# A change to a kernel

A Trainium2 kernel in Tile. Each change is traced through the code before it is run; then its result is given, and at the end why.

## The inputs

The reference program's inputs, by name, type and shape:

~~~text
x: float32 [16, 384, 16, 16]
L0_conv_qk_w: float32 [768, 384]
L0_conv_alpha: float32 [1, 12, 1, 1]
L0_conv_beta: float32 [1, 12, 1, 1]
L0_conv_gamma: float32 [1, 12, 1, 1]
L1_conv_dw_w: float32 [384, 1, 7, 7]
L1_conv_dw_b: float32 [384]
L1_conv_ln_g: float32 [384]
L1_conv_ln_b: float32 [384]
L1_conv_w1: float32 [384, 1536]
L1_conv_b1: float32 [1536]
L1_conv_grn_g: float32 [1536]
L1_conv_grn_b: float32 [1536]
L1_conv_w2: float32 [1536, 384]
L1_conv_b2: float32 [384]
L2_conv_fusion_w: float32 [384, 768]
L2_conv_fusion_b: float32 [384]
L2_conv_ln_w: float32 [384]
L2_conv_ln_b: float32 [384]
L3_conv_bn1_w: float32 [384]
L3_conv_bn1_b: float32 [384]
L3_conv_bn1_m: float32 [384]
L3_conv_bn1_v: float32 [384]
L3_conv_cw1: float32 [384, 384]
L3_conv_cb1: float32 [384]
L3_conv_dw: float32 [384, 1, 3, 3]
L3_conv_db: float32 [384]
L3_conv_bn2_w: float32 [384]
L3_conv_bn2_b: float32 [384]
L3_conv_bn2_m: float32 [384]
L3_conv_bn2_v: float32 [384]
L3_conv_cw2: float32 [384, 384]
L3_conv_cb2: float32 [384]
L3_conv_qkv_w: float32 [1152, 384]
L3_conv_proj_w: float32 [384, 384]
L3_conv_proj_b: float32 [384]
L3_conv_ln_w: float32 [384]
L3_conv_ln_b: float32 [384]
L3_conv_mlp_w1: float32 [384, 1536]
L3_conv_mlp_b1: float32 [1536]
L3_conv_mlp_w2: float32 [1536, 384]
L3_conv_mlp_b2: float32 [384]
~~~

## The kernel

This version passes the check below. Parts that the changes do not touch are left out, as marked.

~~~python
from contextlib import ExitStack
import concourse.bass as bass
import concourse.tile as tile
from concourse import mybir
from concourse.bass import ts
from concourse.masks import make_identity
from concourse._compat import with_exitstack
F32 = mybir.dt.float32
AF = mybir.ActivationFunctionType
ALU = mybir.AluOpType
AX = mybir.AxisListType
PSUM = bass.MemoryType.PSUM
P = 128
C = 384
NC = C // P
NB = 2
NF = 8
HW = 16
S = HW * HW
N = NF * S
HD = 32
NPAIR = C // (2 * HD)
FF = 4 * C
NFC = FF // P
BLK = 512
NBLK = N // BLK
NIP = NBLK
NQC = N // P
FIRST = NBLK * NQC // 2 + 12
TURNS = (
    (0, ((0, 0), (0, 1), (0, 2), (0, 3),)),
    (1, ((0, 0),)),
    (0, ((1, 0),)),
    (1, ((0, 1),)),
    (0, ((1, 1), (1, 3), (1, 2),)),
    (1, ((0, 3), (1, 3), (1, 1), (0, 2), (1, 0), (1, 2),)),
)
AFTER = ('x4', 0, 1)
RANK = {
    "mid": ((-31.5, 12.6, 13.4, 26.4), (47.9, 35.9, 5.0, 27.6)),
    "l1": ((44.4, 45.7, 42.4, 2.5), (44.0, 2.7, 67.3, 28.3)),
    "l3c": ((24.3, 27.1, 86.1, -2.6), (119.2, 77.8, 21.7, 84.0)),
    "conv": 105.6,
}
SLACK = 0.16
JUNK = 2
ADDS = ((4, 4, 4, 4), (4, 4, 4, 4))
XB, YB, SB = 12, 2, 22
TB = BLK // P
RB = 2 * HW
HD3 = 48
MOST = 1e18
NJ = 4
PJ = 2 * HD3
NZ = PJ + 2
_VECS = [
# ... lines 57 to 64 left out
_WIDE = ["L1_b1", "L1_grn_g", "L1_grn_b", "L3_mlp_b1"]
_COL, _NCOL = {}, 0
# ... lines 67 to 73 left out
    def __init__(self, tc, engine):
        self.tc, self.engine, self.last = tc, engine, None
    def __getattr__(self, name):
        make = getattr(self.engine, name)
        def pinned(*args, **kw):
            self.last = self.tc.keep_in_program_order(make(*args, **kw))
            return self.last
        return pinned
LAG = {"PE": 0.2, "ACT": 0.14, "DVE": 0.12}
class Op:
    def __init__(self, engine, length, after=(), takes=(), gives=(), makes=None, lag=None, table=None):
        self.engine, self.length, self.after = engine, length, after
        self.lag = LAG.get(engine, 0.0) if lag is None else lag
        self.takes, self.gives, self.makes, self.table = takes, gives, makes, table
        self.ready = None
class Plan:
    def __init__(self, room):
        self.room = {tag: [0.0] * n for tag, n in room.items()}
        self.free_at = {e: 0.0 for e in ("PE", "ACT", "DVE", "SP")}
        self.made, self.table = {}, None
    def start(self, op):
        at = self.free_at.get(op.engine, 0.0)
# ... lines 96 to 109 left out
        at = self.start(op)
# ... lines 111 to 122 left out
        self.table = op.table or self.table
    def level(self, later):
        at = max(self.free_at.values())
        self.free_at = {e: at + later.get(e, 0.0) for e in self.free_at}
    def mark(self, key):
        self.made[key] = Op(None, 0.0, lag=0.0)
        self.made[key].ready = 0.0
    def step(self, task):
        if task.head is None or self.start(task.head) is None:
            return False
        self.run(task.head)
        task.advance()
        return True
    def holds(self, task, tag):
        return task.head is not None and not any(t == tag for t, _ in task.head.takes)
    def all(self, tasks, slack):
        while True:
            starts = []
            for t in tasks:
                at = None if t.head is None else self.start(t.head)
                if at is not None:
                    starts.append((at, t.rank, t))
            if not starts:
                assert all(t.head is None for t in tasks), [t.name for t in tasks if t.head]
                return
            first = min(starts, key=lambda s: s[:2])[0] + slack
            self.step(min((s for s in starts if s[0] <= first), key=lambda s: (s[1], s[0]))[2])
class Task:
    def __init__(self, name, rank, ops):
        self.name, self.rank, self.ops = name, rank, ops
        self.head = next(ops, None)
    def advance(self):
        self.head = next(self.ops, None)
def channel_means(dve, pool, X, cols, b):
    parts = pool.tile([P, NC, NBLK], F32, tag="parts", name=f"parts_{b}")
    gm = pool.tile([P, NC], F32, tag="gm", name=f"gm_{b}")
    def part(n):
        dve.tensor_reduce(parts[:, :, n], X[b][n], AX.X, ALU.add)
    def whole():
        dve.tensor_reduce(gm, parts, AX.X, ALU.add)
        dve.scalar_tensor_tensor(gm, gm, -1.0 / N, cols("gamma"), ALU.mult, ALU.mult)
    return gm, [*(lambda n=n: part(n) for n in range(NBLK)), whole]
def attention_general(tc, X, L0, block, col, cols, ident, first_loads):
    nc = tc.nc
    with ExitStack() as actx:
        wqp = actx.enter_context(tc.tile_pool(name="wqp", bufs=1))
        wqk_sb = wqp.tile([P, NC, 2, C], F32, name="wqk_sb")
        first_loads(wqk_sb)
        vp = actx.enter_context(tc.tile_pool(name="vp", bufs=NQC))
        qkp = actx.enter_context(tc.tile_pool(name="qkp", bufs=2))
        ep = actx.enter_context(tc.tile_pool(name="ep", bufs=2))
        np_ = actx.enter_context(tc.tile_pool(name="np", bufs=4))
        sp = actx.enter_context(tc.tile_pool(name="sp", bufs=2))
        ps1 = actx.enter_context(tc.tile_pool(name="ps1", bufs=2, space=PSUM))
        ps2 = actx.enter_context(tc.tile_pool(name="ps2", bufs=2, space=PSUM))
        psa = actx.enter_context(tc.tile_pool(name="psa", bufs=2, space=PSUM))
        def bank(name):
            return ps1.tile([P, BLK], F32, tag="bank", name=name)
        for b in range(NB):
            V = []
            for t in range(NQC):
# ... lines 184 to 188 left out
                v = vp.tile([P, NPAIR, 3, HD], F32, tag="v", name=f"v_{b}_{t}")
# ... lines 190 to 200 left out
            for pr in range(NPAIR):
                g, half = pr // 2, pr % 2
                q = qkp.tile([P, N], F32, tag="q", name=f"q_{b}_{pr}")
                k = qkp.tile([P, N], F32, tag="k", name=f"k_{b}_{pr}")
                for n in range(NBLK):
                    pp = bank(f"qk_{b}_{pr}_{n}")
                    for w in range(2):
                        for c in range(NC):
                            nc.tensor.matmul(
                                pp[ts(w, 2 * HD), :],
                                wqk_sb[:, c, w, ts(pr, 2 * HD)],
                                X[b][n][:, c, :],
# ... lines 213 to 228 left out
                mx = sp.tile([P, 2 * NQC, NBLK], F32, tag="mx", name=f"mx_{b}_{pr}")
# ... lines 230 to 240 left out
                nm = sp.tile([P, 2 * NQC], F32, tag="nm", name=f"nm_{b}_{pr}")
# ... lines 242 to 244 left out
                nmT = sp.tile([2 * NQC, P], F32, tag="nmT", name=f"nmT_{b}_{pr}")
# ... lines 246 to 253 left out
                for n in range(NBLK):
                    av = psa.tile([P, BLK], F32, tag="av", name=f"av_{b}_{pr}_{n}")
                    for t in range(NQC):
                        st = ps2.tile([P, 2, BLK], F32, tag="st", name=f"st_{b}_{pr}_{n}_{t}")
# ... lines 258 to 266 left out
                        e = ep.tile([P, 2, BLK], F32, tag="e", name=f"e_{b}_{pr}_{n}_{t}")
# ... lines 268 to 276 left out
                    if half == 0:
                        va[n] = np_.tile([P, BLK], F32, tag="va", name=f"va_{b}_{g}_{n}")
                        dn[n] = np_.tile([P, BLK], F32, tag="dn", name=f"dn_{b}_{g}_{n}")
# ... lines 280 to 283 left out
                    if half == 1:
                        xg = np_.tile([P, BLK], F32, tag="xg", name=f"xg_{b}_{g}_{n}", bufs=1)
# ... lines 286 to 292 left out
                        nc.vector.reciprocal(dn[n], dn[n])
                        nc.vector.tensor_tensor(va[n], va[n], dn[n], ALU.mult)
                        nc.vector.scalar_tensor_tensor(
                            L0[b][n][:, g, :], va[n], col("beta", g), xg, ALU.mult, ALU.add
                        )
def attention(tc, X, L0, block, small, col, cols, ident, ones, load_qk, banks, fill, bound):
    nc = tc.nc
    pe, act, dve = (InOrder(tc, e) for e in (nc.tensor, nc.scalar, nc.vector))
    units = [(b, g) for b in range(NB) for g in range(NC)]
    with ExitStack() as actx:
        pool = lambda name, bufs, **kw: actx.enter_context(tc.tile_pool(name=name, bufs=bufs, **kw))
        wqk_sb = pool("wqp", 1).tile([P, NC, 2, C], F32, name="wqk_sb")
        load_qk(wqk_sb)
        ep = pool("ep", 8)
        sp = pool("sp", 4)
        op = pool("op", 2)
        pst = pool("pst", 3, space=PSUM)
        pacc = pool("pacc", 1, space=PSUM)
        def bank2(name):
            return pst.tile([P, 2, BLK], F32, tag="st", name=name)
        banks.append(lambda name: bank2(name)[:, 0, :])
        fill(-1)
        def projections(b, g):
            made = {w: [None] * NBLK for w in "qkv"}
            u = b * NC + g
            def qk(j, n):
                w = "qk"[j]
                pp = bank2(f"p{w}_{u}_{n}")
                for c in range(NC):
                    pe.matmul(
                        pp[:, 0, :],
                        wqk_sb[:, c, j, ts(g, P)],
                        X[b][n][:, c, :],
                        start=(c == 0),
                        stop=(c == NC - 1),
                    )
                o = made[w][n] = small(f"{w}_{u}_{n}")
                (act.copy if j == 0 else dve.tensor_copy)(o, pp[:, 0, :])
                return 2.7 - 0.6 * j
            def values(n):
                pp = bank2(f"pv_{u}_{n}")
                for t in range(TB):
                    pe.transpose(pp[:, 0, ts(t, P)], X[b][n][:, g, ts(t, P)], ident)
                o = made["v"][n] = small(f"v_{u}_{n}")
                act.copy(o, pp[:, 0, :])
                return 0.5
            step = lambda f, *a: lambda: f(*a)
            early = [step(qk, 1, 0), step(qk, 0, 0), step(values, 0)]
            early += [step(qk, 1, 1), step(qk, 1, 2), step(values, 1)]
            early += [step(qk, 1, 3), step(values, 2), step(values, 3)]
            late = [step(qk, 0, n) for n in range(1, NBLK)]
            return made, early, late
        due = {}
        def unit(u, made, gm):
# ... lines 347 to 350 left out
            def scores(n, t):
                es = []
                for i in range(2):
                    es.append(ep.tile([P, 2, BLK], F32, tag="e", name=f"e_{u}_{n}_{t}_{i}"))
# ... lines 355 to 367 left out
            def weighted(n, t, es):
                if t == 0:
                    acc["av"] = pacc.tile([P, BLK], F32, tag="av", name=f"av_{u}_{n}")
# ... lines 371 to 379 left out
                for i in range(2):
                    if at == 0:
                        sums[i] = es[i]
                    elif at == 1:
                        s = sp.tile([P, 2, BLK], F32, tag="s", name=f"s_{u}_{n}_{t}_{i}")
# ... lines 385 to 399 left out
                if t == NQC - 1:
                    va = op.tile([P, BLK], F32, tag="va", name=f"va_{u}_{n}")
                    act.activation(va, acc["av"], AF.Copy, scale=1.0)
                    xg = op.tile([P, BLK], F32, tag="xg", name=f"xg_{u}_{n}")
# ... lines 404 to 407 left out
            def weights(n, t, summed, at):
                if t == adds[n] - 1 and at.start == 0:
                    acc["dn"] = pacc.tile([P, BLK], F32, tag="dn", name=f"dn_{u}_{n}")
                for h in range(4):
                    pe.matmul(
                        acc["dn"][HD * h : HD * (h + 1), at],
                        ones[:, :HD],
                        summed[h // 2][:, h % 2, at],
                        start=(t == adds[n] - 1 and at.start == 0),
                        stop=(t == NQC - 1),
                    )
            def finish(n, va, xg):
# ... lines 420 to 422 left out
                r = op.tile([P, BLK], F32, tag="r", name=f"r_{u}_{n}")
                act.activation(r, acc["dn"], AF.Identity, accum_out=bound[:, 0, k : k + 1])
                def invert(i):
                    dve.reciprocal(r[:, ts(i, P)], r[:, ts(i, P)])
                def scale():
                    junk = op.tile([P, BLK], F32, tag="junk", name=f"junk_{u}_{n}", bufs=1)
                    act.activation(junk, r, AF.Identity, accum_out=bound[:, 1, k : k + 1])
                    dve.tensor_tensor(va, va, r, ALU.mult)
                def put():
                    dve.scalar_tensor_tensor(
                        L0[b][n][:, g, :], va, col("beta", g), xg, ALU.mult, ALU.add
                    )
# ... lines 435 to 439 left out
        for b, (_, steps) in enumerate(means):
            for i, s in enumerate(steps):
                due[b * NC * NBLK * NQC - 36 * b + 3 * i] = [s]
        made, early, late_steps = projections(*units[0])
        for s in early:
            s()
        before = None
        for u, (b, g) in enumerate(units):
# ... lines 448 to 452 left out
            for n in range(NBLK):
                for t in range(NQC):
# ... lines 455 to 459 left out
                    if t in (0, 4, 8) and steps:
                        added = steps.pop(0)()
                    fill((u * NBLK + n) * NQC + t, added)
            assert not steps
        before()
        while due:
# ... lines 466 to 469 left out
def conv_seq_kernel(
    ctx: ExitStack,
    tc: tile.TileContext,
    x: bass.AP,
    wqk: bass.AP,
    vecs: bass.AP,
    w1: bass.AP,
    w2: bass.AP,
    fusion_wT: bass.AP,
    cw1T: bass.AP,
# ... lines 480 to 487 left out
):
    nc = tc.nc
    fast = unsafe is not None
    const = ctx.enter_context(tc.tile_pool(name="const", bufs=1))
    blocks = ctx.enter_context(tc.tile_pool(name="blocks", bufs=XB))
    def block(name, tag="x"):
        return blocks.tile([P, NC, BLK], F32, tag=tag, name=name, bufs=XB if tag == "x" else YB)
    X = {b: [block(f"x_{b}_{n}") for n in range(NBLK)] for b in range(NB)}
    vec = const.tile([P, _NCOL], F32, name="vec")
    mk = const.tile([P, NZ + PJ], F32, name="mk")
    def load_x(b, n):
        nc.sync.dma_start(X[b][n], x[:, b, ts(n, BLK)].rearrange("(c p) n -> p c n", p=P))
    def load_qk(t, groups=range(NC)):
        for g in groups:
            for j in range(2):
                nc.sync.dma_start(
                    t[:, :, j, ts(g, P)], wqk[:, j, ts(g, P)].rearrange("(c p) o -> p c o", p=P)
                )
    def first_loads(t):
        load_qk(t, [0])
        for n in range(NBLK):
            load_x(0, n)
        load_qk(t, range(1, NC))
        nc.sync.dma_start(mk, masks)
        for n in range(NBLK):
            load_x(1, n)
    nc.scalar.dma_start(vec, vecs)
    ident = const.tile([P, P], F32, name="ident")
    make_identity(nc, ident)
    ones = const.tile([P, P], F32, name="ones")
    nc.vector.memset(ones, 1.0)
    def col(name, c, k=0):
        at, n = _COL[name]
        return vec[:, at + c * n + k : at + c * n + k + 1]
    def cols(name, n=NC):
        at, _ = _COL[name]
        return vec[:, at : at + n]
    def constant(value, name):
        t = const.tile([P, 1], F32, name=name)
        nc.vector.memset(t, value)
        return t
    eps6, eps5 = constant(1e-6, "eps6"), constant(1e-5, "eps5")
    minus1, half1 = constant(-1.0, "minus1"), constant(0.5, "half1")
    bn = []
    for k, bias in (("L3_bn1_", None), ("L3_bn2_", "L3_db")):
        sc = const.tile([P, NC], F32, name=f"sc_{k}")
        sh = const.tile([P, NC], F32, name=f"sh_{k}")
# ... lines 535 to 545 left out
    dw3 = const.tile([P, NC, 9], F32, name="dw3")
# ... lines 547 to 552 left out
    fb = const.tile([P, NC], F32, name="fb")
    cb1 = const.tile([P, NC], F32, name="cb1")
    bound = const.tile([P, 2, NB * NC * NBLK], F32, name="bound")
    pe, act, dve = (InOrder(tc, e) for e in (nc.tensor, nc.scalar, nc.vector))
    banks = []
    pools = {}
    def open_pool(name, bufs, **kw):
        pools[name] = ctx.enter_context(tc.tile_pool(name=name, bufs=bufs, **kw))
    def small(name):
        return pools["s"].tile([P, BLK], F32, tag="s", name=name)
    def mm(name):
        return banks[-1](name)
    def load(pool, name, src, shape, pn=P):
        t = pools[pool].tile([P, *shape], F32, tag=pool, name=name)
        nc.sync.dma_start(t[:pn], src.rearrange("(k p) o -> p k o", p=pn))
        return t
    def vector(n, **kw):
        return Op("DVE", 0.07 + 0.00104 * n, **kw)
    def fused(n, **kw):
        return Op("DVE", 0.13 + 0.00104 * n, **kw)
    def scalar(n, columns=0, **kw):
        return Op("ACT", 0.04 + 0.00086 * n + 0.1 * columns, **kw)
    def tensor(n, **kw):
        return Op("PE", 0.00168 * n, **kw)
    plan = Plan({"s": SB, "mm": 8, "x": XB - 2 * NBLK, "y": YB, "wa": NC, "wb": NC})
    L0 = {b: [None] * NBLK for b in range(NB)}
    Y, W = {}, {}
    FG = FF // NC
    NG = FG // P
    def weights(pool, w, k, first):
        yield Op("SP", 2.5, takes=[(pool, 1)], makes=(pool, first, k), lag=0.0 if pool == "wa" and first + k == 0 else 3.0)
        W[pool, first, k] = (
            load(pool, f"{pool}_{first}_{k}", w[:, ts(k, FG)], (NC, FG))
            if pool == "wa"
            else load(pool, f"{pool}_{first}_{k}", w[ts(k, FG), :], (NG, C))
        )
    def middle_weights():
# ... lines 590 to 597 left out
        for k in range(3):
            yield Op("SP", 2.0, makes=("qkv", k), lag=3.0)
            W["qkv"].append(load("wm", f"qkv_{k}", qkv_wT[:, ts(k, C)], (NC, C)))
        yield Op("SP", 2.0, makes="pw", lag=3.0)
        W["pw"] = load("wp", "pw", proj_wT, (NJ, C), pn=PJ)
    def fusion_bias():
        yield tensor(NC, takes=[("mm", 1)])
        pm = mm("pm")
        pe.matmul(pm[:, :NC], ones, cols("L2_fusion_b"), start=True, stop=True)
        fm = pools["tiny"].tile([P, 1], F32, tag="fm1", name="fm1")
        yield vector(NC, gives=[("mm", 1)])
        dve.tensor_reduce(fm, pm[:, :NC], AX.X, ALU.add)
        yield vector(NC)
        dve.scalar_tensor_tensor(
            fb, fm.to_broadcast([P, NC]), -1.0 / C, cols("L2_fusion_b"), ALU.mult, ALU.add
        )
    def prepare():
        for k in range(2):
            fw = pools["tiny"].tile([P, NC], F32, tag="fm", name=f"fm_{k}")
# ... lines 617 to 635 left out
        yield vector(NC, gives=[("mm", 1)])
# ... lines 637 to 641 left out
    def safety():
        yield vector(2 * NB * NC * NBLK, after=[("hid", 0, 1, 0)])
        top = pools["tiny"].tile([P, 1], F32, tag="top", name="top")
        dve.tensor_reduce(top, bound, AX.XY, ALU.max)
        yield tensor(P, takes=[("mm", 1)])
        pt = mm("pt")
        pe.transpose(pt[:1, :P], top, ident)
        yield vector(P, gives=[("mm", 1)])
        flag = pools["tiny"].tile([1, 1], F32, tag="flag", name="flag")
# ... lines 651 to 654 left out
        dve.tensor_copy(unsafe, flag)
    def depthwise(y, src, weight, bias, taps, last, **kw):
        r = taps // 2
        s3, y3 = (t.rearrange("p (h w) -> p h w", w=RB) for t in (src, y))
        prev = scalar(BLK, 2, **kw)
        yield prev
        act.activation(y, src, AF.Identity, scale=weight(r * taps + r), bias=bias)
# ... lines 662 to 679 left out
    def together(*parts):
        parts = [[next(p), p] for p in parts]
        while parts:
            for p in list(parts):
                yield p[0]
                p[0] = next(p[1], None)
                if p[0] is None:
                    parts.remove(p)
    def convolutions():
        todo = [[(0, 0, 0), (0, 1, 0)], [(0, 0, 1), (0, 0, 2)], [(0, 1, 1), (0, 1, 2)]]
        todo += [[(b, i, c) for c in range(NC)] for b in range(NB) for i in range(NBLK)][YB:]
        for chunks in todo:
            for b, i, c in chunks:
                if c == 0:
                    tag = "y" if b == 0 or i < YB else "x"
                    after = [] if tag == "y" else [AFTER]
                    yield Op(None, 0.0, after=after, takes=[(tag, 1)], lag=0.0)
                    Y[b, i] = block(f"y_{b}_{i}", tag)
            yield from together(
                *(
                    depthwise(
                        Y[b, i][:, c, :],
                        L0[b][i][:, c, :],
                        lambda k, c=c: col("L1_dw_w", c, k),
                        col("L1_dw_b", c),
                        7,
                        ("y", b, i, c),
                        after=[("l0", b, i, c)],
                    )
                    for b, i, c in chunks
                )
            )
    def paired(t):
        return t.rearrange("p (s f) -> p s f", f=2)
    def wide(t):
        return t.unsqueeze(1).to_broadcast([P, NC, BLK])
# ... lines 716 to 723 left out
        m = tensor(BLK, after=[a], takes=[("mm", 1)])
        yield m
        su = mm(f"su_{name}")
        pe.matmul(su, ones, s[0], start=True, stop=True)
# ... lines 728 to 731 left out
    def scaled(d, eps, name, after, s=None):
# ... lines 733 to 744 left out
        m = tensor(BLK, after=[a], takes=[("mm", 1)])
        yield m
        sv = mm(f"sv_{name}")
        pe.matmul(sv, ones, s[0], start=True, stop=True)
# ... lines 749 to 758 left out
    def affine(d, w, b, after):
        made = []
        for c in range(NC):
            made.append(scalar(BLK, 2, after=[after]))
            yield made[c]
            act.activation(
                d[:, c, :], d[:, c, :], AF.Identity, scale=col(w, c), bias=col(b, c)
            )
        return made
    def hidden(d, first, bias, name, after, turn, done, last, extra=None):
        hid, made = [], []
        for f in range(NFC):
# ... lines 771 to 796 left out
        return hid, made
    def second(hid, first, name, ready, last, before=None):
        po = []
        for f in range(NFC):
# ... lines 801 to 820 left out
    def layer1(b, i):
        n = f"l1_{b}_{i}"
        at, before, last = turns[b, i, 0]
# ... lines 824 to 827 left out
        gx = pools["tiny"].tile([P, 2, NFC], F32, tag="gx", name=f"gx_{n}")
        squares = []
        def norms(f, h):
            for k in range(2):
                sq = Op("ACT", 0.43 + 0.13 * (k == 0))
                yield sq
                junk = pools["tiny"].tile([P, S], F32, tag="junk", name=f"junk_{n}_{f}_{k}", bufs=JUNK)
                act.activation(
                    junk, paired(h)[:, :, k], AF.Square, accum_out=gx[:, k, f : f + 1]
                )
            squares.append(sq)
        hid, _ = yield from hidden(
            y, at, "L1_b1", n, ds, before, ("hid", b, i, 0), last, norms
        )
# ... lines 842 to 846 left out
        gs = pools["tiny"].tile([P, 2], F32, tag="gs", name=f"gs_{n}")
        dve.tensor_reduce(gs, gx, AX.X, ALU.add)
        m = tensor(120, after=[a], takes=[("mm", 1)])
# ... lines 850 to 854 left out
        gm = pools["tiny"].tile([P, 2], F32, tag="gmean", name=f"gmean_{n}")
# ... lines 856 to 887 left out
    def centred_later(n, b, i):
        a = Op(None, 0.0, after=[("y", b, i, c) for c in range(NC)], lag=0.0)
        yield a
        return (yield from centred(Y[b, i], Y[b, i], n, [a]))
    def sobel(xv, t, ex, ey, after):
        rows = lambda t: t.rearrange("p c (h w) -> p (c h) w", w=RB)
        xs, tr = rows(xv), rows(t)
# ... lines 895 to 941 left out
        xv = L0[b][i]
# ... lines 943 to 975 left out
    def layer3a(b, i):
# ... lines 977 to 982 left out
            m = tensor(NC * BLK, after=[a], takes=[("mm", 1)])
# ... lines 984 to 1010 left out
        for c in range(NC):
# ... lines 1012 to 1027 left out
            dve.scalar_tensor_tensor(xv, pd, col("L3_cb2", c), xv, ALU.add, ALU.add)
    def phi(o, t, s, pn, m):
        s = s[:pn, : t.shape[-1]]
        a = scalar(t.shape[-1], 1, after=[m], gives=[("mm", 1)])
        yield a
        act.activation(s, t, AF.Square, bias=minus1[:pn])
        a = scalar(t.shape[-1], 1, after=[a], table="exp")
        yield a
        act.activation(o, s, AF.Exp, scale=-0.5, bias=half1[:pn])
        return a
    def layer3b(b, i):
        n = f"l3b_{b}_{i}"
        xv = L0[b][i]
# ... lines 1041 to 1044 left out
        kvs, sums = [], []
        for k in range(2):
            kps, vts, waits = [], [], []
            for half in range(2):
# ... lines 1049 to 1054 left out
                    made.append(tensor(NC * C, after=[a], takes=[("mm", 1)]))
# ... lines 1056 to 1078 left out
                waits += [e, c]
            m = tensor(8 * 101, after=waits, takes=[("mm", 1)])
            yield m
            pkv = mm(f"pkv_{n}_{k}").rearrange("p (j e) -> p j e", j=NJ)
            for j in range(NJ):
                for half in range(2):
                    pe.matmul(
                        pkv[:PJ, j, :NZ],
                        kps[half][:, ts(j, PJ)],
                        vts[half][:, j, :NZ],
                        start=(half == 0),
                        stop=(half == 1),
                    )
            sums.append(vector(NJ * NZ, after=[m], gives=[("mm", 1)]))
            yield sums[-1]
            kv = small(f"kv_{n}_{k}").rearrange("p (j e) -> p j e", j=NJ)
            nc.gpsimd.memset(kv[:PJ, :, NZ:], 0.0)
            dve.tensor_tensor(
                kv[:PJ, :, :NZ],
                pkv[:PJ, :, :NZ],
                mk[:PJ, :NZ].unsqueeze(1).to_broadcast([PJ, NJ, NZ]),
                ALU.mult,
            )
            kvs.append(kv)
        qp, queries = [], []
        for j in range(NJ):
            m = tensor(NC * BLK, takes=[("mm", 1)])
            yield m
            pq = mm(f"pq_{n}_{j}")
            for c in range(NC):
                pe.matmul(
                    pq[:PJ],
                    W["qkv"][0][:, c, ts(j, PJ)],
                    xv[:, c, :],
                    start=(c == 0),
                    stop=(c == NC - 1),
                )
            qp.append(small(f"qp_{n}_{j}"))
            queries.append((yield from phi(qp[j][:PJ], pq[:PJ], qp[j], PJ, m)))
        m = tensor(2 * 300, after=[*sums, *queries], takes=[("mm", 1)])
        yield m
        pz = mm(f"pz_{n}")
        for k in range(2):
            for j in range(NJ):
                pe.matmul(
                    paired(pz[ts(j, HD), :])[:, :, k],
                    kvs[k][:PJ, j, PJ:],
                    paired(qp[j])[:PJ, :, k],
                    start=True,
                    stop=True,
                )
        a = scalar(BLK, 1, after=[m], gives=[("mm", 1)])
        yield a
        z = small(f"z_{n}")
        act.activation(z, pz, AF.Identity, bias=eps6)
        a = Op("DVE", 3.27, after=[a])
        yield a
        dve.reciprocal(z, z)
        m = tensor(600, after=[a], takes=[("mm", NJ)])
        yield m
        zb = [mm(f"zb_{n}_{j}") for j in range(NJ)]
        for j in range(NJ):
            pe.matmul(zb[j][:PJ], mk[ts(j, HD), NZ:], z[ts(j, HD), :], start=True, stop=True)
        ao = []
        for j in range(NJ):
            a = scalar(BLK, after=[m], gives=[("mm", 1)])
            yield a
            zs = small(f"zs_{n}_{j}")
            act.copy(zs[:PJ], zb[j][:PJ])
            p = tensor(2 * 260, takes=[("mm", 1)])
            yield p
            pn = mm(f"pn_{n}_{j}")
            for k in range(2):
                pe.matmul(
                    paired(pn[:PJ])[:, :, k],
                    kvs[k][:PJ, j, :PJ],
                    paired(qp[j])[:PJ, :, k],
                    start=True,
                    stop=True,
                )
            a = vector(BLK, after=[a, p], gives=[("mm", 1)])
            yield a
            dve.tensor_tensor(qp[j][:PJ], pn[:PJ], zs[:PJ], ALU.mult)
            ao.append(a)
        for c in range(NC):
            m = tensor(
                NJ * BLK, after=ao, takes=[("mm", 1)], gives=[("s", 9)] if c == NC - 1 else []
            )
            yield m
            pp = mm(f"pp_{n}_{c}")
            for j in range(NJ):
                pe.matmul(
                    pp, W["pw"][:PJ, j, ts(c, P)], qp[j][:PJ], start=(j == 0), stop=(j == NJ - 1)
                )
            yield fused(
                BLK, after=[m], gives=[("mm", 1)], makes=("x4", b, i) if c == NC - 1 else None
            )
            xc = xv[:, c, :]
# ... lines 1177 to 1185 left out
        at, before, last = turns[b, i, 1]
# ... lines 1187 to 1204 left out
    turns, before = {}, None
    for at, (k, group) in enumerate(TURNS):
        for b, i in group:
            turns[b, i, k] = (at, before, (b, i) == group[-1])
            before = ("hid", b, i, k)
    bias = Task("bias", 0, fusion_bias())
    conv = Task("conv", RANK["conv"], convolutions())
    def rank(kind, b, i):
        return RANK[kind][b][i]
    def chain(*parts):
        for p in parts:
            yield from p
    tasks = []
    for b in range(NB):
# ... lines 1219 to 1223 left out
    if fast:
        open_pool("s", SB)
        open_pool("tiny", 2)
        room = 0.0
        def fill(t, added=0.0):
            nonlocal room
            if t < 0:
                while plan.step(bias):
                    pass
                return
            if t % NQC == 9 and t > NQC:
                u, i = divmod(t // NQC - 1, NBLK)
                plan.mark(("l0", u // NC, i, u % NC))
            room = min(3.0, room + 2.2 + added - 2.28 * (t % 4 != 1) - 0.8 * (2 < t % NQC < 9))
            if NC * NBLK * NQC - 36 < t <= NC * NBLK * NQC - 21 and t % 3 == 0:
                room -= 1.7
            if ("y", 0, 0, NC - 1) in plan.made and t % 4 == 1 and plan.holds(lead, "wa"):
                room -= lead.head.length if lead.head.engine == "DVE" else 0.0
                plan.step(lead)
            while t >= FIRST and room > 0 and ("y", 0, YB - 1, NC - 1) not in plan.made:
                if not plan.step(conv):
                    break
                room -= 0.56
        attention(
            tc, X, L0, block, small, col, cols, ident, ones, first_loads, banks, fill, bound
        )
    else:
        attention_general(tc, X, L0, block, col, cols, ident, first_loads)
        open_pool("s", SB)
        open_pool("tiny", 2)
    open_pool("wa", NC, reuse_waits="tile")
    open_pool("wb", NC, reuse_waits="tile")
    open_pool("wm", 7, reuse_waits="tile")
    open_pool("wp", 1, reuse_waits="tile")
    open_pool("mm", 8, space=PSUM, reuse_waits="tile")
    banks[:] = [lambda name: pools["mm"].tile([P, BLK], F32, tag="mm", name=name)]
# ... lines 1260 to 1267 left out
    mlps = [(w1, w2), (mlp_w1, mlp_w2)]
    def mlp_weights(pool, which):
        return Task(
            f"{pool}_{which[0]}",
            0,
            chain(
                *(
                    weights(pool, mlps[TURNS[s][0]][pool == "wb"], k, s)
                    for s in which
                    for k in range(NC)
                )
            ),
        )
# ... lines 1281 to 1286 left out
_OUT = ((NB, NIP, C, BLK), "float32")
def _layout(i):
    import numpy as np
    def rows(v):
        return np.ascontiguousarray(v)
    a = {}
    x = np.asarray(i["x"]).reshape(NB, NIP, 2, C, HW, HW)
    a["x"] = rows(x.transpose(3, 0, 1, 4, 5, 2)).reshape(C, NB, N)
    a["wqk"] = rows(np.asarray(i["L0_conv_qk_w"]).T).reshape(C, 2, C)
    def perch(name):
        v = np.asarray(i[name])
        if name in ("L0_conv_alpha", "L0_conv_beta", "L0_conv_gamma"):
            v = np.repeat(v.reshape(-1), HD)
        v = v.reshape(-1, P, v.size // (NFC * P if v.size == FF else C))
        return v.transpose(1, 0, 2).reshape(P, -1)
# ... lines 1302 to 1309 left out
    a["w2"] = rows(i["L1_conv_w2"])
    a["fusion_wT"] = rows(np.asarray(i["L2_conv_fusion_w"]).T)
    a["cw1T"] = rows(np.asarray(i["L3_conv_cw1"]).T)
    a["cw2T"] = rows(np.asarray(i["L3_conv_cw2"]).T)
    a["qkv_wT"] = rows(np.asarray(i["L3_conv_qkv_w"]).T)
    a["proj_wT"] = rows(np.asarray(i["L3_conv_proj_w"]).T)
    a["mlp_w1"] = rows(i["L3_conv_mlp_w1"])
    a["mlp_w2"] = rows(i["L3_conv_mlp_w2"])
    heads = np.kron(np.eye(2, dtype=np.float32), np.ones((HD3, 1), np.float32))
    a["masks"] = np.zeros((P, NZ + PJ), np.float32)
    a["masks"][:PJ, :NZ] = np.concatenate([heads @ heads.T, heads], axis=1)
    for j in range(NJ):
        a["masks"][HD * j : HD * j + 2, NZ:] = heads.T
    return a
def kernel(**inputs):
    import numpy as np
    import concourse.bacc as bacc
    from concourse.bass_utils import run_bass_kernel_spmd
    nc = bacc.Bacc("TRN2", target_bir_lowering=False, num_devices=1)
    arrays, args = {}, []
    for name, a in _layout(inputs).items():
        arrays[f"in_{name}_dram"] = a
        args.append(
            nc.dram_tensor(
                f"in_{name}_dram", a.shape, mybir.dt.from_np(a.dtype), kind="ExternalInput"
            ).ap()
        )
    shape, dtype = _OUT
    args.append(
        nc.dram_tensor(
            "out_0_dram", shape, mybir.dt.from_np(np.dtype(dtype)), kind="ExternalOutput"
        ).ap()
    )
    with tile.TileContext(nc) as tc:
        with tc.tile_pool(name="choice", bufs=1) as pool:
            unsafe = pool.tile([1, 1], mybir.dt.int32, name="unsafe")
            conv_seq_kernel(tc, *args, unsafe)
            taken = nc.values_load(unsafe[:1, :1], min_val=0, max_val=1)
            with tc.If(taken > 0):
                conv_seq_kernel(tc, *args, None)
    r = run_bass_kernel_spmd(nc, [arrays], core_ids=[0])
    got = np.asarray(r.results[0]["out_0_dram"])
    got = got.reshape(NB, NIP, C, HW, HW, 2).transpose(0, 1, 5, 2, 3, 4)
    return np.ascontiguousarray(got).reshape(NB * NF, C, HW, HW)
~~~

## The check

Each version is built for the chip and then run in the instruction-level simulator with its race detector on. The run must end, and the outputs must be finite and agree with the reference within bounds. A version can fail by a data race, a semaphore race, a deadlock, NaN or inf, wrong values, a read of memory that it has not written, or a refusal by the build. The simulator fills memory that was never written with NaN and refuses most reads of bytes that still belong to an earlier tile. Tile gives a tile its slot at its first write; tiles of one tag take their slots in the order in which the code first writes them, while other ready work may be reordered; a deadlock over slots is found when the kernel is built.

## Change 1, to the kernel above

~~~diff
--- before.py
+++ after.py
@@ -26,23 +26,17 @@
 NBLK = N // BLK
 NIP = NBLK
 NQC = N // P
+SLOTS = ((0, 4, 8), (0, 4), (0, 4), (0,))
 FIRST = NBLK * NQC // 2 + 12
 TURNS = (
-    (0, ((0, 0), (0, 1), (0, 2), (0, 3),)),
-    (1, ((0, 0),)),
-    (0, ((1, 0),)),
-    (1, ((0, 1),)),
-    (0, ((1, 1), (1, 3), (1, 2),)),
-    (1, ((0, 3), (1, 3), (1, 1), (0, 2), (1, 0), (1, 2),)),
+    (0, ((0, 0), (0, 1), (0, 2), (0, 3))),
+    (1, ((0, 0), (0, 1), (0, 2), (0, 3))),
+    (0, ((1, 0), (1, 1), (1, 2), (1, 3))),
+    (1, ((1, 0), (1, 1), (1, 2), (1, 3))),
 )
-AFTER = ('x4', 0, 1)
-RANK = {
-    "mid": ((-31.5, 12.6, 13.4, 26.4), (47.9, 35.9, 5.0, 27.6)),
-    "l1": ((44.4, 45.7, 42.4, 2.5), (44.0, 2.7, 67.3, 28.3)),
-    "l3c": ((24.3, 27.1, 86.1, -2.6), (119.2, 77.8, 21.7, 84.0)),
-    "conv": 105.6,
-}
-SLACK = 0.16
+AFTER = ("x4", 0, NBLK - 1)
+RANK = {"mid": 10, "l1": 20, "l3c": 30, "conv": 90}
+SLACK = 0.2
 JUNK = 2
 ADDS = ((4, 4, 4, 4), (4, 4, 4, 4))
 XB, YB, SB = 12, 2, 22
@@ -52,7 +46,8 @@
 MOST = 1e18
 NJ = 4
 PJ = 2 * HD3
-NZ = PJ + 2
+NZ = PJ + 2 * NJ
+MK = PJ + NJ * 2 * NJ
 _VECS = [
     ("alpha", 1), ("beta", 1), ("gamma", 1),
     ("L1_dw_w", 49), ("L1_dw_b", 1), ("L1_ln_g", 1), ("L1_ln_b", 1), ("L1_b2", 1),
@@ -166,7 +161,7 @@
     nc = tc.nc
     with ExitStack() as actx:
         wqp = actx.enter_context(tc.tile_pool(name="wqp", bufs=1))
-        wqk_sb = wqp.tile([P, NC, 2, C], F32, name="wqk_sb")
+        wqk_sb = wqp.tile([P, NC, 2, NC, P], F32, name="wqk_sb")
         first_loads(wqk_sb)
         vp = actx.enter_context(tc.tile_pool(name="vp", bufs=NQC))
         qkp = actx.enter_context(tc.tile_pool(name="qkp", bufs=2))
@@ -208,7 +203,7 @@
                         for c in range(NC):
                             nc.tensor.matmul(
                                 pp[ts(w, 2 * HD), :],
-                                wqk_sb[:, c, w, ts(pr, 2 * HD)],
+                                wqk_sb[:, g, w, c, ts(half, 2 * HD)],
                                 X[b][n][:, c, :],
                                 start=(c == 0),
                                 stop=(c == NC - 1),
@@ -295,13 +290,13 @@
                         nc.vector.scalar_tensor_tensor(
                             L0[b][n][:, g, :], va[n], col("beta", g), xg, ALU.mult, ALU.add
                         )
-def attention(tc, X, L0, block, small, col, cols, ident, ones, load_qk, banks, fill, bound):
+def attention(tc, X, xt, L0, block, small, col, cols, ones, load_qk, banks, fill, bound):
     nc = tc.nc
     pe, act, dve = (InOrder(tc, e) for e in (nc.tensor, nc.scalar, nc.vector))
     units = [(b, g) for b in range(NB) for g in range(NC)]
     with ExitStack() as actx:
         pool = lambda name, bufs, **kw: actx.enter_context(tc.tile_pool(name=name, bufs=bufs, **kw))
-        wqk_sb = pool("wqp", 1).tile([P, NC, 2, C], F32, name="wqk_sb")
+        wqk_sb = pool("wqp", 1).tile([P, NC, 2, NC, P], F32, name="wqk_sb")
         load_qk(wqk_sb)
         ep = pool("ep", 8)
         sp = pool("sp", 4)
@@ -321,7 +316,7 @@
                 for c in range(NC):
                     pe.matmul(
                         pp[:, 0, :],
-                        wqk_sb[:, c, j, ts(g, P)],
+                        wqk_sb[:, g, j, c, :],
                         X[b][n][:, c, :],
                         start=(c == 0),
                         stop=(c == NC - 1),
@@ -330,16 +325,13 @@
                 (act.copy if j == 0 else dve.tensor_copy)(o, pp[:, 0, :])
                 return 2.7 - 0.6 * j
             def values(n):
-                pp = bank2(f"pv_{u}_{n}")
-                for t in range(TB):
-                    pe.transpose(pp[:, 0, ts(t, P)], X[b][n][:, g, ts(t, P)], ident)
                 o = made["v"][n] = small(f"v_{u}_{n}")
-                act.copy(o, pp[:, 0, :])
-                return 0.5
+                nc.sync.dma_start(o, xt[b, g, n])
+            def key(n):
+                values(n)
+                return qk(1, n)
             step = lambda f, *a: lambda: f(*a)
-            early = [step(qk, 1, 0), step(qk, 0, 0), step(values, 0)]
-            early += [step(qk, 1, 1), step(qk, 1, 2), step(values, 1)]
-            early += [step(qk, 1, 3), step(values, 2), step(values, 3)]
+            early = [step(key, 0), step(qk, 0, 0)] + [step(key, n) for n in range(1, NBLK)]
             late = [step(qk, 0, n) for n in range(1, NBLK)]
             return made, early, late
         due = {}
@@ -457,8 +449,8 @@
                     if before:
                         before()
                     before = lambda f=weighted, a=(n, t, es): f(*a)
-                    if t in (0, 4, 8) and steps:
-                        added = steps.pop(0)()
+                    if t in SLOTS[n]:
+                        added = steps.pop(0)() if steps else 0.0
                     fill((u * NBLK + n) * NQC + t, added)
             assert not steps
         before()
@@ -471,6 +463,7 @@
     ctx: ExitStack,
     tc: tile.TileContext,
     x: bass.AP,
+    xt: bass.AP,
     wqk: bass.AP,
     vecs: bass.AP,
     w1: bass.AP,
@@ -494,15 +487,12 @@
         return blocks.tile([P, NC, BLK], F32, tag=tag, name=name, bufs=XB if tag == "x" else YB)
     X = {b: [block(f"x_{b}_{n}") for n in range(NBLK)] for b in range(NB)}
     vec = const.tile([P, _NCOL], F32, name="vec")
-    mk = const.tile([P, NZ + PJ], F32, name="mk")
+    mk = const.tile([P, MK + C], F32, name="mk")
     def load_x(b, n):
-        nc.sync.dma_start(X[b][n], x[:, b, ts(n, BLK)].rearrange("(c p) n -> p c n", p=P))
+        nc.sync.dma_start(X[b][n], x[b, n])
     def load_qk(t, groups=range(NC)):
         for g in groups:
-            for j in range(2):
-                nc.sync.dma_start(
-                    t[:, :, j, ts(g, P)], wqk[:, j, ts(g, P)].rearrange("(c p) o -> p c o", p=P)
-                )
+            nc.sync.dma_start(t[:, g], wqk[g])
     def first_loads(t):
         load_qk(t, [0])
         for n in range(NBLK):
@@ -599,7 +589,7 @@
             yield Op("SP", 2.0, makes=("qkv", k), lag=3.0)
             W["qkv"].append(load("wm", f"qkv_{k}", qkv_wT[:, ts(k, C)], (NC, C)))
         yield Op("SP", 2.0, makes="pw", lag=3.0)
-        W["pw"] = load("wp", "pw", proj_wT, (NJ, C), pn=PJ)
+        W["pw"] = load("wp", "pw", proj_wT, (NC, C))
     def fusion_bias():
         yield tensor(NC, takes=[("mm", 1)])
         pm = mm("pm")
@@ -1089,86 +1079,115 @@
                         start=(half == 0),
                         stop=(half == 1),
                     )
-            sums.append(vector(NJ * NZ, after=[m], gives=[("mm", 1)]))
+            sums.append(vector(NJ * NZ + 70, after=[m], gives=[("mm", 1)]))
             yield sums[-1]
             kv = small(f"kv_{n}_{k}").rearrange("p (j e) -> p j e", j=NJ)
             nc.gpsimd.memset(kv[:PJ, :, NZ:], 0.0)
             dve.tensor_tensor(
-                kv[:PJ, :, :NZ],
-                pkv[:PJ, :, :NZ],
-                mk[:PJ, :NZ].unsqueeze(1).to_broadcast([PJ, NJ, NZ]),
+                kv[:PJ, :, :PJ],
+                pkv[:PJ, :, :PJ],
+                mk[:PJ, :PJ].unsqueeze(1).to_broadcast([PJ, NJ, PJ]),
+                ALU.mult,
+            )
+            dve.tensor_tensor(
+                kv[:PJ, :, PJ:NZ],
+                pkv[:PJ, :, PJ:NZ],
+                mk[:PJ, PJ:MK].rearrange("p (j e) -> p j e", j=NJ),
                 ALU.mult,
             )
             kvs.append(kv)
         qp, queries = [], []
-        for j in range(NJ):
+        for c in range(NC):
             m = tensor(NC * BLK, takes=[("mm", 1)])
             yield m
-            pq = mm(f"pq_{n}_{j}")
-            for c in range(NC):
+            pq = mm(f"pq_{n}_{c}")
+            for k in range(NC):
                 pe.matmul(
-                    pq[:PJ],
-                    W["qkv"][0][:, c, ts(j, PJ)],
-                    xv[:, c, :],
-                    start=(c == 0),
-                    stop=(c == NC - 1),
-                )
-            qp.append(small(f"qp_{n}_{j}"))
-            queries.append((yield from phi(qp[j][:PJ], pq[:PJ], qp[j], PJ, m)))
-        m = tensor(2 * 300, after=[*sums, *queries], takes=[("mm", 1)])
+                    pq,
+                    W["qkv"][0][:, k, ts(c, P)],
+                    xv[:, k, :],
+                    start=(k == 0),
+                    stop=(k == NC - 1),
+                )
+            a = scalar(BLK, 1, after=[m], gives=[("mm", 1)])
+            yield a
+            qp.append(small(f"qp_{n}_{c}"))
+            act.activation(qp[c], pq, AF.Square, bias=minus1)
+            if c == 0:
+                rest = small(f"qp_{n}_{NC}")
+            for o, rows in ((qp[c], slice(PJ)), (rest[ts(c, HD)], slice(PJ, P))):
+                e = scalar(BLK, 1, after=[a], table="exp")
+                yield e
+                act.activation(
+                    o[rows] if rows.start is None else o,
+                    qp[c][rows],
+                    AF.Exp,
+                    scale=-0.5,
+                    bias=half1[rows],
+                )
+                queries.append(e)
+        qp.append(rest)
+        m = tensor(4 * 270, after=[*sums, *queries], takes=[("mm", 1)])
         yield m
         pz = mm(f"pz_{n}")
         for k in range(2):
-            for j in range(NJ):
-                pe.matmul(
-                    paired(pz[ts(j, HD), :])[:, :, k],
-                    kvs[k][:PJ, j, PJ:],
-                    paired(qp[j])[:PJ, :, k],
-                    start=True,
-                    stop=True,
-                )
+            for last in range(2):
+                for c in range(NC):
+                    j = NC if last else c
+                    pe.matmul(
+                        paired(pz[ts(c, HD)])[:, :, k],
+                        kvs[k][:PJ, j, PJ:],
+                        paired(qp[j])[:PJ, :, k],
+                        start=not last,
+                        stop=bool(last),
+                    )
         a = scalar(BLK, 1, after=[m], gives=[("mm", 1)])
         yield a
         z = small(f"z_{n}")
-        act.activation(z, pz, AF.Identity, bias=eps6)
+        act.activation(z[:PJ], pz[:PJ], AF.Identity, bias=eps6[:PJ])
         a = Op("DVE", 3.27, after=[a])
         yield a
-        dve.reciprocal(z, z)
-        m = tensor(600, after=[a], takes=[("mm", NJ)])
+        dve.reciprocal(z[:PJ], z[:PJ])
+        m = tensor(600, after=[a], takes=[("mm", NC)])
         yield m
-        zb = [mm(f"zb_{n}_{j}") for j in range(NJ)]
-        for j in range(NJ):
-            pe.matmul(zb[j][:PJ], mk[ts(j, HD), NZ:], z[ts(j, HD), :], start=True, stop=True)
+        zb = [mm(f"zb_{n}_{c}") for c in range(NC)]
+        for c in range(NC):
+            pe.matmul(
+                zb[c], mk[ts(c, HD), MK + c * P : MK + (c + 1) * P], z[ts(c, HD)],
+                start=True, stop=True,
+            )
         ao = []
-        for j in range(NJ):
+        for c in range(NC):
             a = scalar(BLK, after=[m], gives=[("mm", 1)])
             yield a
-            zs = small(f"zs_{n}_{j}")
-            act.copy(zs[:PJ], zb[j][:PJ])
+            zs = small(f"zs_{n}_{c}")
+            act.copy(zs, zb[c])
             p = tensor(2 * 260, takes=[("mm", 1)])
             yield p
-            pn = mm(f"pn_{n}_{j}")
+            pn = mm(f"pn_{n}_{c}")
             for k in range(2):
-                pe.matmul(
-                    paired(pn[:PJ])[:, :, k],
-                    kvs[k][:PJ, j, :PJ],
-                    paired(qp[j])[:PJ, :, k],
-                    start=True,
-                    stop=True,
-                )
+                for r in range(4):
+                    j, at = (c, r) if r < NC else (NC, c)
+                    pe.matmul(
+                        paired(pn[ts(r, HD)])[:, :, k],
+                        kvs[k][:PJ, j, ts(at, HD)],
+                        paired(qp[j])[:PJ, :, k],
+                        start=True,
+                        stop=True,
+                    )
             a = vector(BLK, after=[a, p], gives=[("mm", 1)])
             yield a
-            dve.tensor_tensor(qp[j][:PJ], pn[:PJ], zs[:PJ], ALU.mult)
+            dve.tensor_tensor(qp[c], pn, zs, ALU.mult)
             ao.append(a)
         for c in range(NC):
             m = tensor(
-                NJ * BLK, after=ao, takes=[("mm", 1)], gives=[("s", 9)] if c == NC - 1 else []
+                NC * BLK, after=ao, takes=[("mm", 1)], gives=[("s", 9)] if c == NC - 1 else []
             )
             yield m
             pp = mm(f"pp_{n}_{c}")
-            for j in range(NJ):
+            for k in range(NC):
                 pe.matmul(
-                    pp, W["pw"][:PJ, j, ts(c, P)], qp[j][:PJ], start=(j == 0), stop=(j == NJ - 1)
+                    pp, W["pw"][:, k, ts(c, P)], qp[k], start=(k == 0), stop=(k == NC - 1)
                 )
             yield fused(
                 BLK, after=[m], gives=[("mm", 1)], makes=("x4", b, i) if c == NC - 1 else None
@@ -1210,7 +1229,7 @@
     bias = Task("bias", 0, fusion_bias())
     conv = Task("conv", RANK["conv"], convolutions())
     def rank(kind, b, i):
-        return RANK[kind][b][i]
+        return RANK.get((kind, b, i), RANK[kind])
     def chain(*parts):
         for p in parts:
             yield from p
@@ -1245,7 +1264,7 @@
                     break
                 room -= 0.56
         attention(
-            tc, X, L0, block, small, col, cols, ident, ones, first_loads, banks, fill, bound
+            tc, X, xt, L0, block, small, col, cols, ones, first_loads, banks, fill, bound
         )
     else:
         attention_general(tc, X, L0, block, col, cols, ident, first_loads)
@@ -1290,9 +1309,13 @@
     def rows(v):
         return np.ascontiguousarray(v)
     a = {}
-    x = np.asarray(i["x"]).reshape(NB, NIP, 2, C, HW, HW)
-    a["x"] = rows(x.transpose(3, 0, 1, 4, 5, 2)).reshape(C, NB, N)
-    a["wqk"] = rows(np.asarray(i["L0_conv_qk_w"]).T).reshape(C, 2, C)
+    x = np.asarray(i["x"]).reshape(NB, NIP, 2, NC, P, HW, HW)
+    x = x.transpose(0, 1, 4, 3, 5, 6, 2).reshape(NB, NBLK, P, NC, BLK)
+    a["x"] = rows(x)
+    x = x.reshape(NB, NBLK, P, NC, TB, P).transpose(0, 3, 1, 5, 4, 2)
+    a["xt"] = rows(x).reshape(NB, NC, NBLK, P, BLK)
+    w = np.asarray(i["L0_conv_qk_w"]).reshape(2, NC, P, NC, P)
+    a["wqk"] = rows(w.transpose(1, 4, 0, 3, 2))
     def perch(name):
         v = np.asarray(i[name])
         if name in ("L0_conv_alpha", "L0_conv_beta", "L0_conv_gamma"):
@@ -1311,15 +1334,21 @@
     a["fusion_wT"] = rows(np.asarray(i["L2_conv_fusion_w"]).T)
     a["cw1T"] = rows(np.asarray(i["L3_conv_cw1"]).T)
     a["cw2T"] = rows(np.asarray(i["L3_conv_cw2"]).T)
-    a["qkv_wT"] = rows(np.asarray(i["L3_conv_qkv_w"]).T)
-    a["proj_wT"] = rows(np.asarray(i["L3_conv_proj_w"]).T)
+    order = np.concatenate(
+        [np.r_[c * PJ : (c + 1) * PJ, NC * PJ + c * HD : NC * PJ + (c + 1) * HD] for c in range(NC)]
+    )
+    a["qkv_wT"] = rows(np.asarray(i["L3_conv_qkv_w"])[[*order, *range(C, 3 * C)]].T)
+    a["proj_wT"] = rows(np.asarray(i["L3_conv_proj_w"]).T[order])
     a["mlp_w1"] = rows(i["L3_conv_mlp_w1"])
     a["mlp_w2"] = rows(i["L3_conv_mlp_w2"])
     heads = np.kron(np.eye(2, dtype=np.float32), np.ones((HD3, 1), np.float32))
-    a["masks"] = np.zeros((P, NZ + PJ), np.float32)
-    a["masks"][:PJ, :NZ] = np.concatenate([heads @ heads.T, heads], axis=1)
+    own = np.zeros((PJ, NJ, NJ, 2), np.float32)
     for j in range(NJ):
-        a["masks"][HD * j : HD * j + 2, NZ:] = heads.T
+        own[:, j, j] = heads
+    a["masks"] = np.zeros((P, MK + C), np.float32)
+    a["masks"][:PJ, :MK] = np.concatenate([heads @ heads.T, own.reshape(PJ, -1)], axis=1)
+    for r in range(4):
+        a["masks"][HD * r + order // HD3, MK + np.arange(C)] = 1.0
     return a
 def kernel(**inputs):
     import numpy as np
~~~

### Trace

1. Hunks in order.
- Constants: `SLOTS` added; `TURNS`, `AFTER`, `RANK`, `SLACK` simplified; `NZ` becomes 96+8=104; `MK` is 96+32=128.
- `attention_general`: `wqk_sb` is `[P, NC, 2, NC, P]`, indexed `[:, g, w, c, ts(half, 64)]`.
- `attention`: takes `xt`, loses `ident`; V comes by DMA into an "s" tile; projection steps are regrouped.
- `conv_seq_kernel`: `xt` argument; `mk` is `[P, 512]`; `load_x` and `load_qk` are plain copies.
- `pw` becomes `(NC, C)` on 128 partitions.
- `layer3b`: two mask multiplies, three query chunks of 128 plus `rest`, and new `pz`, `zb`, `pn` and projection loops.
- `rank` uses a `get`.
- `_layout`: `x`, `xt`, `wqk`, permuted `qkv_wT` and `proj_wT`, new `masks`.

2. Host layouts. `x` becomes (b, n, p, c, h, w, frame), so `x[b, n]` is `[128, 3, 512]`, the tile's shape, with channel c*128+p as before. `xt` takes (b, n, ch, c, TB, tok) through `transpose(0, 3, 1, 5, 4, 2)` to (b, c, n, tok, TB, ch). The removed transposes put X[ch, t*128+tok] at partition tok, column t*128+ch; that is the same place. `wqk` is (j, g, o, c, p) transposed to (g, p, j, c, o); `wqk[g]` fits `t[:, g]`, and `wqk_sb[:, g, j, c, :]` has input channel on the partitions. Dict order x, xt, wqk agrees with the signature.

3. Do the projection steps run out, or come too late? There are three late steps, and early is `key 0`, `qk 0 0`, `key 1..3`: five. `SLOTS` holds 3+2+2+1=8 trips. Lines 448-452, which join the lists, are left out; if late comes first, q1 to q3 are made at t=0, 4, 8 of n=0, before n=1 needs them. The next unit's last key falls at n=3, t=0. For the last unit the late steps use n=0 and later trips take `if steps else 0.0`. Eight steps meet eight slots, which satisfies `assert not steps`.

4. Could the V loads jam slots of "s"? Each unit writes 12 tiles, in order v0,k0,q0,v1,k1,v2,k2,v3,k3,q1,q2,q3. By n=3 the old unit has 4 k, 4 v and one q live, and the new one 9: 18 of 22, as many as the old order reached. A V load that waits holds, since tiles of one tag take their slots in order of first write, the first writes of the later "s" tiles. `first_loads` was already issued on the SP queue by `load_qk(wqk_sb)`, before `early`, and the MLP pools open only after attention. No load that a slot release needs stands behind it.

5. Is `ident` still read in `attention`? The only printed reader was the removed transpose; other bodies are partly left out. `safety` and `attention_general` still get it from the enclosing function or by argument.

6. Space. In bytes per partition, blocks are 14*6144=86016 and "s" 45056, making 131072. After attention the pools were wa 18432, wb 18432, wm 7*4608=32256, wp 6144, so 206336 before const and tiny. Now wp is 4608, giving 204800, and `mk` grows from 776 to 2048, +1272: 206072, which is lower than the passing peak. In attention the pools add 9216+32768+16384+14528, or 203968 in all, and 205240 with the `mk` growth, also below the old peak. The total does not rise past what fitted.

7. `pkv` and the masks. `vts[half][:, j, :NZ]` now reads columns 96..103 where it read 96..97. The lines that fill `vts` are left out, so whether all eight are ones cannot be checked; no printed line shows a literal 2. `pkv` has 128 columns per j, so 104 fits. Each j closes its group (half 0, half 1) before the next `start` clears bits in the bank; the PSUM page of the Trainium skill says data survives that clear. `kv` gets 0..95 from the first multiply, 96..103 from the second, 104..127 from the memset, so the 32-column read `PJ:` is fully written. `mk[:PJ, PJ:MK]` is 32 columns, 4 by 8, and `own[:, j, j] = heads` leaves only columns 2j and 2j+1 in block j.

8. Queries. `order` lists for chunk c channels 96c..96c+95, then 288+32c..288+32c+31. Square fills all 128 rows of `qp[c]`. Exp for rows 0..95 is in place; the second reads rows 96..127, with bias `half1[96:128]`, and writes `rest` at 32c. Starts 96 and 0/32/64 with 32 rows are whole quadrants. After c=2, `rest` rows 0..95 hold channels 288..383, which is j=3. Matmuls read only `[:PJ]` of it, so its unwritten rows 96..127 stay unread.

9. `pz` accumulation. For k=0, last=0, c=0,1,2 write quadrants 0,1,2 with `start`; last=1 adds j=3 into the same even columns, bits set. For k=1, `start` clears each quadrant's bits, but the even columns are finished and the data stays; odd columns are then begun and added. Do interleaved groups clear one another? No: the three groups lie in different quadrants, which the skill's PSUM page calls independent.

10. z and `zb`. Only `pz[:PJ]` is read, all 96 rows written. Rows 32c+{2c,2c+1,6,7} are real sums; others are 0, plus 1e-6, giving a finite 1e6. `masks[HD*r + order//HD3, MK+col]` selects heads 2c,2c+1 for the first 96 outputs and 6,7 for the last 32, matching row for row; 0*1e6 is 0. `z[ts(c, HD)]` reaches row 95 only. The three outputs go to separate "mm" tiles, hence separate banks, from different row tiles.

11. `pn`. For chunk c, r=0..2 uses j=c, columns 32r, giving channels 96c+32r; r=3 uses j=3, columns 32c, giving 288+32c. That is `order`. Four quadrants are each started once per k; alternating columns stay intact. `dve.tensor_tensor(qp[c], pn, zs)` has one PSUM input. Does overwriting `qp[c]` hurt a later trip? c+1 reads `qp[c+1]` and `qp[3]`, neither of them overwritten. Projection then uses `proj_wT[order]` rows against `qp[k]`, k=0..2: consistent.

12. Plan accounting. "mm": `zb` takes 3 and three scalars give 3; each `pq`, `pz`, `pn` take is returned. "s" in the final part needs 2 kv, 4 query tiles, z and zs, no more than before.

13. Turns. The four turns run b=0 first MLP, b=0 second, b=1 first, b=1 second. `AFTER` blocks the conv of (1,2) until x4 of (0,3); layer 3b of b=0 has no printed need of b=1 conv, so no cycle shows. The printed uses of RANK, `RANK["conv"]` and `rank`, suit scalars, and `min` by rank then time copes with ties. Whether equal ranks let tasks starve over "s" or "mm" depends on bodies left out (`hidden`, `second`, `start`) and lines 1219-1223 and 1281-1286.

14. Weighing. No printed line yields a fault. The riskiest new access is the eight-column tail of `vts`; on the `kv` side the multiply to `PJ:NZ` and the memset from `NZ` close it, while its producer is unprinted. Next is the untuned task order, which could meet an assertion or slot cycle at build. The forecast is a pass.

Verdict before the run: it passes the check (chance of passing: 82 in 100).

### Result

The version passed the check.

## Why change 1 passed

A near version failed with a data race:

~~~text
PsumBankConflict: PSUM bank conflict (core 0): PE WRITE(zb_l3b_0_0_0_9542) and the earlier PE WRITE(zb_l3b_0_0_0_9542) both use PSUM bank 5, partitions 0-31, and nothing orders them: the earlier instruction is PE instruction #4721 and engine PE is only synchronized with PE instructions through #4717. PSUM collision: two Tensor Engine matmuls from different row tiles (stationary operands at SBUF partitions 0 and 32, tiling mode 32x128) write the same PSUM bank quadrant (partitions 0-127 and 0-127) without ordering. The PE array runs different row tiles of one tiling mode concurrently; on trn2 this is NRT error 1004 (PSUM_COLLISION) at 4 or more fp32 columns per matmul and silently wrong sums  [cut]
~~~

From that version to this one:

~~~diff
--- before.py
+++ after.py
@@ -1128,33 +1128,32 @@
                 queries.append(e)
         qp.append(rest)
-        m = tensor(NJ * 2 * 130, after=[*sums, *queries], takes=[("mm", 1)])
+        m = tensor(4 * 270, after=[*sums, *queries], takes=[("mm", 1)])
         yield m
-        pz = mm(f"pz_{n}")[:, :S]
-        for j in range(NJ):
-            for r in range(4):
-                pe.matmul(
-                    pz[ts(r, HD)],
-                    kvs[r % 2][:PJ, j, PJ:],
-                    paired(qp[j])[:PJ, :, r % 2],
-                    start=(j == 0),
-                    stop=(j == NJ - 1),
-                )
-        a = scalar(S, 1, after=[m], gives=[("mm", 1)])
-        yield a
-        z = small(f"z_{n}")[:, :S]
-        act.activation(z, pz, AF.Identity, bias=eps6)
-        a = Op("DVE", 1.65, after=[a])
-        yield a
-        dve.reciprocal(z, z)
+        pz = mm(f"pz_{n}")
+        for k in range(2):
+            for last in range(2):
+                for c in range(NC):
+                    j = NC if last else c
+                    pe.matmul(
+                        paired(pz[ts(c, HD)])[:, :, k],
+                        kvs[k][:PJ, j, PJ:],
+                        paired(qp[j])[:PJ, :, k],
+                        start=not last,
+                        stop=bool(last),
+                    )
+        a = scalar(BLK, 1, after=[m], gives=[("mm", 1)])
+        yield a
+        z = small(f"z_{n}")
+        act.activation(z[:PJ], pz[:PJ], AF.Identity, bias=eps6[:PJ])
+        a = Op("DVE", 3.27, after=[a])
+        yield a
+        dve.reciprocal(z[:PJ], z[:PJ])
         m = tensor(600, after=[a], takes=[("mm", NC)])
         yield m
         zb = [mm(f"zb_{n}_{c}") for c in range(NC)]
-        for c, r in ((0, 0), (1, 1), (2, 2), (0, 1), (1, 2), (2, 3)):
+        for c in range(NC):
             pe.matmul(
-                paired(zb[c])[:, :, r % 2],
-                mk[ts(r, HD), MK + c * P : MK + (c + 1) * P],
-                z[ts(r, HD)],
-                start=True,
-                stop=True,
+                zb[c], mk[ts(c, HD), MK + c * P : MK + (c + 1) * P], z[ts(c, HD)],
+                start=True, stop=True,
             )
         ao = []
~~~

The easiest place to break was the spread of reciprocals through `zb`. Its stationary slices `mk[ts(c, HD), ...]` start at SBUF partitions 0, 32 and 64, so they are three row tiles. The PSUM page of the Trainium skill says, and the message repeats, that writes from different row tiles of one tiling mode into one bank and quadrant collide unless ordered. Queue order on PE is not enough, since such tiles run concurrently.

In the near version, `for c, r in ((0, 0), (1, 1), (2, 2), (0, 1), (1, 2), (2, 3))` wrote each `zb[c]` twice, once per column parity, from row tiles r = c and c + 1. The message shows `zb_l3b_0_0_0`, bank 5, stationary operands at SBUF partitions 0 and 32: that is (0, 0) and (0, 1). Disjoint columns did not help.

Here `for c in range(NC)` writes `zb[c]` once, all 512 columns, from one row tile, and each `zb[c]` is its own full-bank "mm" tile. That became possible because `pz` now keeps both frame parities in one quadrant per chunk through `paired(pz[ts(c, HD)])[:, :, k]`. The `pz` and `pn` matmuls all contract `[:PJ]` from partition 0, so they share a row position, and no second row tile writes their banks. The kernel before the change also made one matmul per `zb[j]`.

The trace in hindsight. The forecast was right. Step 10 decided it: "The three outputs go to separate "mm" tiles, hence separate banks, from different row tiles." It does not spell out that one matmul per bank is the protection, and step 14 ranked the `vts` tail as the riskiest access instead.



The pass settles the open doubts for the simulated run: the unprinted `vts` columns of step 7 gave acceptable values, and the task order of step 13 met no assertion or slot deadlock. Steps 3, 5, 7 and 13 rested partly on left-out lines. A chip run is not run.

To carry over. When small-K matmuls at different SBUF start partitions are regrouped, list for each PSUM bank and quadrant the row tiles of one tiling mode that write it; disjoint columns and PE queue order do not make two row tiles of one tiling mode safe.
